# A change to a kernel

A Trainium2 kernel in Tile. Each change is traced through the code before it is run; then its result is given, and at the end why.

## The inputs

From the reference program:

~~~python
kernel_name = 'mk_conv_attn_hybrid_d2_conv_nhwc256_2e4f96'
~~~

The reference program's inputs, by name, type and shape:

~~~text
x: float32 [8, 56, 56, 256]
L0_conv_qkv_w: float32 [768, 256]
L0_conv_qkv_b: float32 [768]
L0_conv_lepe_w: float32 [256, 1, 3, 3]
L0_conv_lepe_b: float32 [256]
L0_conv_out_w: float32 [256, 256]
L0_conv_out_b: float32 [256]
L1_attn_Wq: float32 [256, 256]
L1_attn_bq: float32 [256]
L1_attn_Wk: float32 [256, 256]
L1_attn_bk: float32 [256]
L1_attn_Wv: float32 [256, 256]
L1_attn_bv: float32 [256]
L1_ffn_U_i: float32 [256, 256]
L1_ffn_V_i: float32 [256, 256]
L1_ffn_b_i: float32 [256]
L1_ffn_U_f: float32 [256, 256]
L1_ffn_V_f: float32 [256, 256]
L1_ffn_b_f: float32 [256]
L1_ffn_U_c: float32 [256, 256]
L1_ffn_V_c: float32 [256, 256]
L1_ffn_b_c: float32 [256]
L1_ffn_U_o: float32 [256, 256]
L1_ffn_V_o: float32 [256, 256]
L1_ffn_b_o: float32 [256]
~~~

## The kernel

This version passes the check below.

~~~python
from contextlib import ExitStack
import concourse.bass as bass
import concourse.tile as tile
from concourse import mybir
from concourse._compat import with_exitstack
from concourse.masks import make_identity
F32 = mybir.dt.float32
U32 = mybir.dt.uint32
AF = mybir.ActivationFunctionType
ALU = mybir.AluOpType
AX = mybir.AxisListType
PSUM = bass.MemoryType.PSUM
DRAM = bass.MemoryType.DRAM
SP = mybir.EngineType.SP
P = 128
C = 256
NWIN = 7
R = 8
W = NWIN * R
S = R * R
NREG = NWIN * NWIN
ROW = NWIN * S
N = NREG * S
HD = C // 8
TOPK = 4
KEYS = TOPK * S
ROUNDS = KEYS // 8 // 8
QB = 112
NQB = ROW // QB
NBLK = N // QB
HALO = 3
KB = QB + 2 * HALO
LINES = ROW + 2 * W
LEAD = QB + HALO
TB = 16
PRIORITY = 3000
GATES = 3
J = 4
UJ = C // J
GJ = GATES * UJ
SCALE = 1.0 / 16.0
REPLACED = -3.0e38
MASKED = -1.0e30
def _rsqrt(nc, out, var, eps, mhalf):
    nc.gpsimd.tensor_scalar(out, var, eps, None, ALU.add)
    nc.gpsimd.tensor_tensor(out, out, mhalf, ALU.pow)
def _halve(nc, t, views):
    for v in views:
        for g in (0, 2):
            w = v.rearrange("p (j g u) -> p j g u", g=GATES, u=UJ)[:, :, g, :]
            nc.vector.tensor_scalar(w, w, 0.5, None, ALU.mult)
@with_exitstack
def _layers(ctx: ExitStack, tc, a, out):
    x, xt, xh = a["x"], a["xt"], a["xh"]
    nc = tc.nc
    nb = x.shape[0]
    const = ctx.enter_context(tc.tile_pool(name="const", bufs=1))
    images_p = ctx.enter_context(tc.tile_pool(name="images", bufs=nb))
    rowp = ctx.enter_context(tc.tile_pool(name="row", bufs=2))
    keep = ctx.enter_context(tc.tile_pool(name="keep", bufs=2))
    one = ctx.enter_context(tc.tile_pool(name="one", bufs=1))
    work = ctx.enter_context(tc.tile_pool(name="work", bufs=3))
    two = ctx.enter_context(tc.tile_pool(name="two", bufs=2))
    small = ctx.enter_context(tc.tile_pool(name="small", bufs=6))
    image = ctx.enter_context(tc.tile_pool(name="image", bufs=1))
    rwork = ctx.enter_context(tc.tile_pool(name="r_work", bufs=3))
    dram = ctx.enter_context(tc.tile_pool(name="dram", bufs=1, space=DRAM))
    ps_sc = ctx.enter_context(tc.tile_pool(name="ps_sc", bufs=2, space=PSUM))
    ps_pt = ctx.enter_context(tc.tile_pool(name="ps_pt", bufs=1, space=PSUM))
    ps_av = ctx.enter_context(tc.tile_pool(name="ps_av", bufs=1, space=PSUM))
    ps_mm = ctx.enter_context(tc.tile_pool(name="ps_mm", bufs=2, space=PSUM))
    ps_r = ctx.enter_context(tc.tile_pool(name="ps_r", bufs=1, space=PSUM))
    def bank():
        return ps_mm.tile([P, 512], F32, name="mm")
    ident = const.tile([P, P + 32], F32, name="ident")
    nc.gpsimd.memset(ident, 0.0)
    make_identity(nc, ident[:, :P])
    mhalf = const.tile([P, NQB + 1], F32, name="mhalf")
    nc.vector.memset(mhalf, -0.5)
    grp = const.tile([P, P], F32, name="grp")
    nc.gpsimd.memset(grp, 0.125)
    for mult, base, step in ((1, 0, -8), (-1, 7, 8)):
        nc.gpsimd.affine_select(
            out=grp, in_=grp, compare_op=ALU.is_ge, fill=0.0, base=base,
            pattern=[[step, P // 8], [0, 8]], channel_multiplier=mult,
        )
    mask = const.tile([QB, 3, KB], F32, name="mask")
    nc.gpsimd.memset(mask, 0.0)
    for v in range(3):
        bounds = [(-1, 0, 1), (1, 2 * HALO, -1)]
        if v == 0:
            bounds.append((0, -HALO, 1))
        if v == 2:
            bounds.append((0, KB - HALO - 1, -1))
        for mult, base, step in bounds:
            nc.gpsimd.affine_select(
                out=mask[:, v, :], in_=mask[:, v, :], compare_op=ALU.is_ge, fill=MASKED,
                base=base, pattern=[[step, KB]], channel_multiplier=mult,
            )
    def load(name, shape, src):
        t = const.tile(shape, F32, name=name)
        nc.sync.dma_start(t, src)
        return t
    w0 = load("w0", [P, 2, 3 * C], a["w0t"].rearrange("(k p) o -> p k o", p=P))
    b0 = load("b0", [P, 6], a["b0c"])
    cw = load("cw", [P, 2, 9], a["lepe_w"].rearrange("(k p) t -> p k t", p=P))
    cb = load("cb", [P, 2], a["lepe_b"])
    wo = load("wo", [P, 2, C], a["wot"].rearrange("(k p) o -> p k o", p=P))
    w1 = load("w1", [P, 2, 3 * C], a["w1t"].rearrange("(k p) o -> p k o", p=P))
    b1 = load("b1", [P, 4], a["b1c"])
    wu = load("wu", [P, 2, GATES * C], a["ut"].rearrange("(k p) o -> p k o", p=P))
    bv0 = load("bv0", [QB, C], a["bv0"].to_broadcast((QB, C)))
    bo = load("bo", [QB, C], a["bo"].to_broadcast((QB, C)))
    bv1 = load("bv1", [KB, C], a["bv1"].to_broadcast((KB, C)))
    bu = load("bu", [QB, GATES * C], a["br"].to_broadcast((QB, GATES * C)))
    _halve(nc, wu, [wu[:, k, :] for k in range(2)])
    _halve(nc, bu, [bu])
    diag = const.tile([P, 2, 9, P], F32, name="diag")
    for k in range(2):
        for t in range(9):
            nc.vector.tensor_scalar(diag[:, k, t, :], ident[:, :P], cw[:, k, t : t + 1], None, ALU.mult)
    def norm_and_route(b, im):
        def chunk(p):
            xc = two.tile([P, 2, ROW], F32, name="xchunk")
            nc.sync.dma_start(
                xc, xt[b, :, p * ROW : (p + 1) * ROW].rearrange("(k q) s -> q k s", k=2)
            )
            return xc
        def stats(p):
            if p == 0:
                im["st"] = image.tile([P, 2, NWIN, 6], F32, name="gst")
                im["pool"] = image.tile([P, 2, NREG], F32, name="pool")
            xc = chunk(p)
            for k in range(2):
                nc.vector.bn_stats(im["st"][:, k, p, :], xc[:, k, :])
            nc.vector.tensor_reduce(
                im["pool"][:, :, p * NWIN : (p + 1) * NWIN],
                xc.rearrange("p k (n s) -> p k n s", s=S), AX.X, ALU.add,
            )
        def groups():
            st = im["st"]
            mv = image.tile([P, 2, 2], F32, name="gmv")
            for k in range(2):
                nc.vector.bn_aggr(mv[:, k, :], st[:, k].rearrange("p j s -> p (j s)"))
            im["gm"] = gm = images_p.tile([P, 2, 2], F32, name="gm")
            pm = bank()
            nc.tensor.matmul(pm[:, 0:2], grp, mv[:, :, 0], start=True, stop=True)
            nc.vector.tensor_copy(gm[:, 0, :], pm[:, 0:2])
            d = image.tile([P, 2], F32, name="gd")
            nc.vector.tensor_tensor(d, mv[:, :, 0], gm[:, 0, :], ALU.subtract)
            nc.vector.tensor_tensor(d, d, d, ALU.mult)
            nc.vector.tensor_tensor(d, d, mv[:, :, 1], ALU.add)
            pv = bank()
            nc.tensor.matmul(pv[:, 0:2], grp, d, start=True, stop=True)
            nc.vector.tensor_copy(gm[:, 1, :], pv[:, 0:2])
            im["rs"] = rs = images_p.tile([P, 2], F32, name="grs")
            _rsqrt(nc, rs, gm[:, 1, :], 1e-5, mhalf[:, 0:2])
        def route():
            pool = im["pool"]
            nc.vector.tensor_scalar(pool, pool, 1.0 / S, None, ALU.mult)
            normalize(im, pool)
            qk = image.tile([P, 4, NREG], F32, name="qkr")
            for m in range(4):
                pr = bank()
                for k in range(2):
                    nc.tensor.matmul(
                        pr[:, :NREG], w0[:, k, m * P : (m + 1) * P], pool[:, k, :],
                        start=(k == 0), stop=(k == 1),
                    )
                nc.scalar.activation(
                    qk[:, m, :], pr[:, :NREG], AF.Identity, bias=b0[:, m : m + 1]
                )
            pa = bank()
            for k in range(2):
                nc.tensor.matmul(
                    pa[:NREG, :NREG], qk[:, k, :], qk[:, 2 + k, :],
                    start=(k == 0), stop=(k == 1),
                )
            ar = image.tile([NREG, NREG], F32, name="ar")
            nc.vector.tensor_copy(ar, pa[:NREG, :NREG])
            top = image.tile([NREG, 8], F32, name="atop")
            im["idx"] = idx = images_p.tile([NREG, 8], U32, name="aidx")
            nc.vector.max(top, ar)
            nc.vector.max_index(idx, top, ar)
            im["kd"] = dram.tile([NREG, P, 2 * S], F32, name=f"kd{b}")
            im["vd"] = dram.tile([N, C], F32, name=f"vd{b}")
        def keys_values(p):
            xn = chunk(p)
            normalize(im, xn)
            ks = two.tile([P, NWIN, 2, S], F32, name="ks")
            for m in range(2):
                pk = bank()
                for k in range(2):
                    nc.tensor.matmul(
                        pk[:, :ROW], w0[:, k, C + m * P : C + (m + 1) * P],
                        xn[:, k, :], start=(k == 0), stop=(k == 1),
                    )
                nc.scalar.activation(
                    ks[:, :, m, :], pk[:, :ROW].rearrange("p (q s) -> p q s", s=S),
                    AF.Identity, bias=b0[:, 2 + m : 3 + m],
                )
            nc.sync.dma_start(
                im["kd"][p * NWIN : (p + 1) * NWIN].rearrange("q p s -> p q s"),
                ks.rearrange("p q k s -> p q (k s)"),
            )
            for i in range(NQB):
                pv = bank()
                for k in range(2):
                    nc.tensor.matmul(
                        pv[:QB, :C], xn[:, k, i * QB : (i + 1) * QB], w0[:, k, 2 * C :],
                        start=(k == 0), stop=(k == 1),
                    )
                vs = two.tile([QB, C], F32, name="vs")
                nc.scalar.copy(vs, pv[:QB, :C])
                nc.gpsimd.tensor_tensor(vs, vs, bv0, ALU.add)
                t0 = p * ROW + i * QB
                nc.sync.dma_start(im["vd"][t0 : t0 + QB], vs)
        return (
            [lambda p=p: stats(p) for p in range(NWIN)]
            + [groups, route]
            + [lambda p=p: keys_values(p) for p in range(NWIN)]
        )
    def normalize(im, t):
        for k in range(2):
            nc.vector.tensor_scalar(
                t[:, k, :], t[:, k, :], im["gm"][:, 0, k : k + 1], im["rs"][:, k : k + 1],
                ALU.subtract, ALU.mult,
            )
    def queries_and_lepe(b, p, im, row):
        def queries():
            row["xn"] = xn = one.tile([P, 2, LINES], F32, name="xn")
            nc.sync.dma_start(xn, xh[b, p].rearrange("(k q) s -> q k s", k=2))
            normalize(im, xn)
            row["q"] = q = rowp.tile([P, 2, ROW], F32, name="q")
            for m in range(2):
                pq = bank()
                for k in range(2):
                    nc.tensor.matmul(
                        pq[:, :ROW], w0[:, k, m * P : (m + 1) * P],
                        xn[:, k, :ROW], start=(k == 0), stop=(k == 1),
                    )
                nc.scalar.activation(
                    q[:, m, :], pq[:, :ROW], AF.Identity, bias=b0[:, m : m + 1]
                )
            row["v"] = v = rowp.tile([P, 2, R + 2, W + 2], F32, name="v")
            nc.gpsimd.memset(v[:, :, :, 0:1], 0.0)
            nc.gpsimd.memset(v[:, :, :, W + 1 :], 0.0)
            if p == 0:
                nc.gpsimd.memset(v[:, :, 0, 1 : W + 1], 0.0)
            if p == NWIN - 1:
                nc.gpsimd.memset(v[:, :, R + 1, 1 : W + 1], 0.0)
            row["sum"] = keep.tile([P, 2, R, W], F32, name="sum")
        def values(m):
            xn, v = row["xn"], row["v"]
            wv = w0[:, :, 2 * C + m * P : 2 * C + (m + 1) * P]
            bv = b0[:, 4 + m : 5 + m]
            pv = bank()
            for k in range(2):
                nc.tensor.matmul(
                    pv[:, :ROW], wv[:, k, :], xn[:, k, :ROW],
                    start=(k == 0), stop=(k == 1),
                )
            nc.scalar.activation(
                v[:, m, 1 : R + 1, 1 : W + 1].rearrange("p r (q s) -> p q r s", s=R),
                pv[:, :ROW].rearrange("p (q r s) -> p q r s", r=R, s=R),
                AF.Identity, bias=bv,
            )
            for near, lo, to in ((p - 1, ROW, 0), (p + 1, ROW + W, R + 1)):
                if not 0 <= near < NWIN:
                    continue
                ph = bank()
                for k in range(2):
                    nc.tensor.matmul(
                        ph[:, :W], wv[:, k, :], xn[:, k, lo : lo + W],
                        start=(k == 0), stop=(k == 1),
                    )
                nc.scalar.activation(v[:, m, to, 1 : W + 1], ph[:, :W], AF.Identity, bias=bv)
        def convolve(m):
            pl = bank()
            for t in range(9):
                nc.tensor.matmul(
                    pl[:, :ROW], diag[:, m, t, :],
                    row["v"][:, m, t // 3 : t // 3 + R, t % 3 : t % 3 + W],
                    start=(t == 0), stop=(t == 8),
                )
            nc.scalar.activation(
                row["sum"][:, m].rearrange("p r w -> p (r w)"), pl[:, :ROW], AF.Identity,
                bias=cb[:, m : m + 1],
            )
        return [
            queries,
            lambda: values(0),
            lambda: values(1),
            lambda: convolve(0),
            lambda: convolve(1),
        ]
    def region(n, qi, im, row):
        _, regs = nc.values_load_multi_w_load_instructions(
            im["idx"][n : n + 1, 0:TOPK], engines=[SP], min_val=0, max_val=NREG - 1,
            skip_runtime_bounds_check_because="max_index returns places in 49 columns",
        )
        kg = work.tile([P, TOPK, 2, S], F32, name="kg")
        vg = work.tile([P, 2, C], F32, name="vg")
        for j, reg in enumerate(regs):
            nc.sync.dma_start(
                kg[:, j].rearrange("p k s -> p (k s)"),
                im["kd"][bass.ds(reg, 1)].rearrange("o p s -> p (o s)"),
            )
            nc.sync.dma_start(
                vg[(j % 2) * S : (j % 2 + 1) * S, j // 2, :], im["vd"][bass.ds(reg * S, S), :]
            )
        av = ps_av.tile([P, 2, S], F32, name="av")
        for g in range(4):
            rows = slice(g * HD, (g + 1) * HD)
            sc = ps_sc.tile([P, KEYS], F32, name="sc")
            for k in range(2):
                nc.tensor.matmul(
                    sc[k * S : (k + 1) * S, :], row["q"][rows, k, qi * S : (qi + 1) * S],
                    kg[rows, :, k, :], start=True, stop=True,
                )
            top = small.tile([P, ROUNDS, 8], F32, name="top")
            left = work.tile([P, KEYS], F32, name="left")
            src = sc
            for r in range(ROUNDS):
                nc.vector.max(top[:, r, :], src)
                nc.vector.match_replace(left, top[:, r, :], src, REPLACED)
                src = left
            nmax = small.tile([P, 1], F32, name="nmax")
            nc.gpsimd.tensor_scalar(nmax, top[:, 0, 0:1], -SCALE, None, ALU.mult)
            pe = work.tile([P, KEYS], F32, name="pe")
            nc.scalar.activation(pe, sc, AF.Exp, bias=nmax, scale=SCALE)
            tot = small.tile([P, 1], F32, name="tot")
            nc.vector.scalar_tensor_tensor(
                pe, left, REPLACED, pe, ALU.is_equal, ALU.mult, accum_out=tot
            )
            inv = small.tile([P, 1], F32, name="inv")
            nc.vector.reciprocal(inv, tot)
            nc.scalar.activation(pe, pe, AF.Copy, scale=inv)
            pt = ps_pt.tile([P, 2, P], F32, name="pt")
            for jj in range(2):
                nc.tensor.transpose(pt[:, jj, :], pe[:, jj * P : (jj + 1) * P], ident[:, :P])
            pts = work.tile([P, 2, P], F32, name="pts")
            nc.scalar.copy(pts, pt)
            for k in range(2):
                for jj in range(2):
                    nc.tensor.matmul(
                        av[rows, k, :], vg[:, jj, k * P + g * HD : k * P + (g + 1) * HD],
                        pts[:, jj, k * S : (k + 1) * S], start=(jj == 0), stop=(jj == 1),
                    )
        def add():
            cols = slice(qi * R, (qi + 1) * R)
            nc.vector.tensor_tensor(
                row["sum"][:, :, :, cols], av.rearrange("p k (r s) -> p k r s", s=R),
                row["sum"][:, :, :, cols], ALU.add,
            )
        return add
    def layer_norm(i, src, mv, rs):
        xl = two.tile([QB, C], F32, name="xln")
        nc.vector.tensor_scalar(
            xl, src, mv[:, i, 0:1], rs[:, i : i + 1], ALU.subtract, ALU.mult
        )
        pt = bank()
        for k in range(2):
            nc.tensor.transpose(
                pt[:, k * QB : (k + 1) * QB], xl[:, k * P : (k + 1) * P], ident[:QB, :QB]
            )
        return pt[:, : 2 * QB].rearrange("p (k t) -> p k t", t=QB)
    def project(b, p, im, row):
        def begin():
            row["x1"] = x1 = keep.tile([QB, NQB, C], F32, name="x1")
            row["xc"] = keep.tile([P, 2, LEAD + ROW + HALO], F32, name="xc")
            row["st"] = small.tile([QB, NQB, 6], F32, name="st")
            row["mv"] = small.tile([QB, NQB, 2], F32, name="mv")
            nc.sync.dma_start(
                x1, x[b, p * ROW : (p + 1) * ROW, :].rearrange("(i t) c -> t i c", t=QB)
            )
            for i in range(NQB):
                nc.gpsimd.tensor_tensor(x1[:, i, :], x1[:, i, :], bo, ALU.add)
        def block(i):
            x1, st, mv = row["x1"], row["st"], row["mv"]
            po = bank()
            for k in range(2):
                nc.tensor.matmul(
                    po[:QB, :C],
                    row["sum"][:, k].rearrange("p r w -> p (r w)")[:, i * QB : (i + 1) * QB],
                    wo[:, k, :], start=(k == 0), stop=(k == 1),
                )
            nc.vector.tensor_tensor(x1[:, i, :], po[:QB, :C], x1[:, i, :], ALU.add)
            nc.vector.bn_stats(st[:, i, :], x1[:, i, :])
            nc.vector.bn_aggr(mv[:, i, :], st[:, i, :])
        def end():
            x1, xc, mv = row["x1"], row["xc"], row["mv"]
            rs = small.tile([QB, NQB], F32, name="rs")
            _rsqrt(nc, rs, mv[:, :, 1], 1e-5, mhalf[:QB, :NQB])
            for i in range(NQB):
                nc.scalar.copy(
                    xc[:, :, LEAD + i * QB : LEAD + (i + 1) * QB],
                    layer_norm(i, x1[:, i, :], mv, rs),
                )
            if p == 0:
                nc.gpsimd.memset(xc[:, :, LEAD - HALO : LEAD], 0.0)
            else:
                nc.gpsimd.tensor_copy(xc[:, :, :LEAD], im["xl"])
            if p == NWIN - 1:
                nc.gpsimd.memset(xc[:, :, LEAD + ROW :], 0.0)
            else:
                im["xl"] = images_p.tile([P, 2, LEAD], F32, name="xl")
                nc.gpsimd.tensor_copy(im["xl"], xc[:, :, ROW : ROW + LEAD])
        return [begin] + [lambda i=i: block(i) for i in range(NQB)] + [end]
    def window_attention(b, p, im, row):
        lo = 0 if p else 1
        hi = NQB + 1 if p == NWIN - 1 else NQB
        def queries_keys():
            xc = row["xc"]
            c0, c1 = lo * QB, hi * QB + 2 * HALO
            row["q1"] = q1 = one.tile([P, 2, LEAD + ROW], F32, name="q1")
            row["k1"] = k1 = one.tile([P, 2, LEAD + ROW + HALO], F32, name="k1")
            for off, t, a0, a1 in ((0, q1, c0 + HALO, c1 - HALO), (2, k1, c0, c1)):
                for m in range(2):
                    for f in range(a0, a1, 512):
                        g = min(f + 512, a1)
                        pq = bank()
                        for k in range(2):
                            nc.tensor.matmul(
                                pq[:, : g - f], w1[:, k, (off + m) * P : (off + m + 1) * P],
                                xc[:, k, f:g], start=(k == 0), stop=(k == 1),
                            )
                        nc.scalar.activation(
                            t[:, m, f:g], pq[:, : g - f], AF.Identity,
                            bias=b1[:, off + m : off + m + 1],
                        )
            row["t2"] = one.tile([QB, NQB + 1, C], F32, name="t2")
            row["st2"] = small.tile([QB, NQB + 1, 6], F32, name="st2")
            row["mv2"] = small.tile([QB, NQB + 1, 2], F32, name="mv2")
        def block(i):
            xc, to = row["xc"], row["t2"]
            x1 = row["x1"][:, i - 1, :] if i else im["x1l"]
            n = NQB * p + i - 1
            pv = bank()
            for k in range(2):
                nc.tensor.matmul(
                    pv[:KB, :C], xc[:, k, i * QB : i * QB + KB], w1[:, k, 2 * C :],
                    start=(k == 0), stop=(k == 1),
                )
            v1 = two.tile([KB, C], F32, name="v1")
            nc.scalar.copy(v1, pv[:KB, :C])
            nc.gpsimd.tensor_tensor(v1, v1, bv1, ALU.add)
            ps = bank()
            for k in range(2):
                nc.tensor.matmul(
                    ps[:QB, :KB], row["q1"][:, k, HALO + i * QB : HALO + (i + 1) * QB],
                    row["k1"][:, k, i * QB : i * QB + KB], start=(k == 0), stop=(k == 1),
                )
            s1 = two.tile([QB, KB], F32, name="s1")
            nc.vector.scalar_tensor_tensor(
                s1, ps[:QB, :KB], SCALE, mask[:, 0 if n == 0 else 2 if n == NBLK - 1 else 1, :],
                ALU.mult, ALU.add,
            )
            nmax = small.tile([QB, 1], F32, name="nmax1")
            nc.vector.tensor_reduce(nmax, s1, AX.X, ALU.max, negate=True)
            tot = small.tile([QB, 1], F32, name="tot1")
            nc.scalar.activation(s1, s1, AF.Exp, bias=nmax, accum_out=tot)
            inv = small.tile([QB, 1], F32, name="inv1")
            nc.vector.reciprocal(inv, tot)
            pt = bank()
            nc.tensor.transpose(pt[:KB, :QB], s1, ident[:QB, :QB])
            p1 = two.tile([KB, QB], F32, name="p1")
            nc.scalar.copy(p1, pt[:KB, :QB])
            po = bank()
            nc.tensor.matmul(po[:QB, :C], p1, v1, start=True, stop=True)
            nc.vector.scalar_tensor_tensor(
                to[:, i, :], po[:QB, :C], inv, x1, ALU.mult, ALU.add
            )
            nc.vector.bn_stats(row["st2"][:, i, :], to[:, i, :])
            nc.vector.bn_aggr(row["mv2"][:, i, :], row["st2"][:, i, :])
        def begin_gates():
            row["rs2"] = small.tile([QB, NQB + 1], F32, name="rs2")
            _rsqrt(
                nc, row["rs2"][:, lo:hi], row["mv2"][:, lo:hi, 1], 1e-5, mhalf[:QB, lo:hi]
            )
            for i in range(lo, hi):
                n = NQB * p + i - 1
                nc.sync.dma_start(t2[n][:, b, :], row["t2"][:, i, :])
            if p < NWIN - 1:
                im["x1l"] = images_p.tile([QB, C], F32, name="x1l")
                nc.gpsimd.tensor_copy(im["x1l"], row["x1"][:, NQB - 1, :])
        def gates(i):
            xl = two.tile([P, 2, QB], F32, name="xlT")
            nc.scalar.copy(xl, layer_norm(i, row["t2"][:, i, :], row["mv2"], row["rs2"]))
            gs = two.tile([QB, GATES * C], F32, name="gs")
            for f, g in ((0, 2 * C), (2 * C, 3 * C)):
                pg = bank()
                for k in range(2):
                    nc.tensor.matmul(
                        pg[:QB, : g - f], xl[:, k, :], wu[:, k, f:g],
                        start=(k == 0), stop=(k == 1),
                    )
                nc.scalar.copy(gs[:, f:g], pg[:QB, : g - f])
            nc.gpsimd.tensor_tensor(gs, gs, bu, ALU.add)
            nc.sync.dma_start(xg[NQB * p + i - 1][:, b, :], gs)
        return (
            [queries_keys]
            + [lambda i=i: block(i) for i in range(lo, hi)]
            + [begin_gates]
            + [lambda i=i: gates(i) for i in range(lo, hi)]
        )
    t2 = [dram.tile([QB, nb, C], F32, name=f"t2d{n}") for n in range(NBLK)]
    xg = [dram.tile([QB, nb, GATES * C], F32, name=f"xgd{n}") for n in range(NBLK)]
    V = load("r_v", [P, 2, GATES * C], a["vt"].rearrange("k p m -> p k m"))
    _halve(nc, V, [V[:, k, :] for k in range(2)])
    nc.vector.tensor_scalar(V, V, 0.5, None, ALU.mult)
    state = {
        "h": const.tile([P, 2, 1, nb], F32, name="r_h0"),
        "hc": const.tile([P, 2, nb], F32, name="r_hc0"),
    }
    for t in state.values():
        nc.vector.memset(t, 0.0)
    state["h"] = state["h"][:, :, 0, :]
    def compact(t):
        return t.rearrange("p (c x) -> p c x", x=32)[:, :, :nb]
    def recurrence(blk):
        n, lo = divmod(blk * TB, QB)
        own = {}
        def begin():
            own["gin"] = gin = rwork.tile([P, GATES * C], F32, name="r_gin", bufs=2)
            own["res"] = res = rwork.tile([P, C], F32, name="r_res", bufs=2)
            own["hs"] = rwork.tile([P, 2, TB, nb], F32, name="r_hs", bufs=2)
            nc.sync.dma_start(gin, xg[n][lo : lo + TB].rearrange("t b g -> (t b) g"))
            nc.sync.dma_start(res, t2[n][lo : lo + TB].rearrange("t b g -> (t b) g"))
        def step(t):
            gin, hs, h, hc = own["gin"], own["hs"], state["h"], state["hc"]
            pic = ps_r.tile([P, 2 * UJ], F32, name="r_pic")
            po = ps_r.tile([P, UJ], F32, name="r_po")
            parts = ((pic, 0, 2 * UJ), (po, 2 * UJ, UJ))
            for to, f, w in parts:
                for j in range(J):
                    nc.tensor.matmul(
                        to[32 * j : 32 * j + 32, :], ident[:, nb * t : nb * t + 32],
                        gin[:, j * GJ + f : j * GJ + f + w],
                        start=True, stop=False, skip_group_check=True,
                    )
            for to, f, w in parts:
                for k in range(2):
                    for j in range(J):
                        nc.tensor.matmul(
                            to[32 * j : 32 * j + nb, :], h[:, k, :],
                            V[:, k, j * GJ + f : j * GJ + f + w],
                            start=False, stop=(k == 1), skip_group_check=True,
                        )
            tic = rwork.tile([P, 2 * UJ], F32, name="r_tic")
            nc.vector.transpose(tic, pic)
            ig = rwork.tile([P, 4, nb], F32, name="r_ig")
            nc.scalar.activation(ig, compact(tic), AF.Tanh)
            to_ = rwork.tile([P, UJ], F32, name="r_to")
            nc.vector.transpose(to_, po)
            og = rwork.tile([P, 2, nb], F32, name="r_og")
            nc.scalar.activation(og, compact(to_), AF.Tanh)
            m = rwork.tile([P, 2, nb], F32, name="r_m")
            nc.vector.scalar_tensor_tensor(
                m, ig[:, 0:2, :], 1.0, ig[:, 2:4, :], ALU.add, ALU.mult
            )
            c = rwork.tile([P, 2, nb], F32, name="r_c")
            nc.vector.scalar_tensor_tensor(c, hc, 0.5, m, ALU.mult, ALU.add)
            tch = rwork.tile([P, 2, nb], F32, name="r_tc")
            nc.scalar.activation(tch, c, AF.Tanh, scale=0.5)
            hn = hs[:, :, t, :]
            nc.vector.scalar_tensor_tensor(hn, og, 1.0, tch, ALU.add, ALU.mult)
            state["h"] = hn
            state["hc"] = hc = rwork.tile([P, 2, nb], F32, name="r_hc")
            nc.gpsimd.tensor_tensor(hc, hn, c, ALU.mult)
        def end():
            hs, res = own["hs"], own["res"]
            pt = bank()[:, : 2 * P].rearrange("p (k q) -> p k q", k=2)
            r = res.rearrange("p (j k u) -> p k j u", j=J, k=2)
            for k in range(2):
                nc.tensor.transpose(
                    pt[:, k, :], hs[:, k].rearrange("p t b -> p (t b)"), ident[:, :P]
                )
            for k in range(2):
                nc.vector.scalar_tensor_tensor(
                    r[:, k], pt[:, k, :].rearrange("p (j u) -> p j u", j=J), 0.5, r[:, k],
                    ALU.mult, ALU.add,
                )
            nc.sync.dma_start(
                out[:, blk * TB : (blk + 1) * TB, :].rearrange("b t c -> t b c"), res
            )
        return [begin] + [lambda t=t: step(t) for t in range(TB)] + [end]
    rows = [(b, p) for p in range(NWIN) for b in range(nb)]
    images = [{} for _ in range(nb)]
    state_of = [{} for _ in rows]
    def after(g):
        b, p = rows[g]
        im, row = images[b], state_of[g]
        return project(b, p, im, row) + window_attention(b, p, im, row)
    steps = []
    ready = 0
    def advance(n):
        with tc.high_priority(offset=PRIORITY):
            for s in steps[:n]:
                s()
        del steps[:n]
    norm = norm_and_route(0, images[0])
    for s in norm + queries_and_lepe(0, 0, images[0], state_of[0]):
        s()
    add = None
    for g, (b, p) in enumerate(rows):
        todo = after(g - 1) if g else []
        if p == 0 and b + 1 < nb:
            todo += norm_and_route(b + 1, images[b + 1])
        if g + 1 < len(rows):
            nb_, np_ = rows[g + 1]
            todo += queries_and_lepe(nb_, np_, images[nb_], state_of[g + 1])
        if p and b == 1:
            blocks = (NQB * p - 1) * QB // TB
            for k in range(ready, blocks):
                steps += recurrence(k)
            ready = blocks
            rate = -(-len(steps) // (NWIN * nb))
        for qi in range(NWIN):
            done = region(p * NWIN + qi, qi, images[b], state_of[g])
            if add is not None:
                add()
            add = done
            n = -(-len(todo) // (NWIN - qi))
            for s in todo[:n]:
                s()
            todo = todo[n:]
            if steps:
                advance(rate)
    add()
    for s in after(len(rows) - 1):
        s()
    for k in range(ready, N // TB):
        steps += recurrence(k)
    advance(len(steps))
def _body(tc, a, out):
    _layers(tc, a, out)
def _layout(i):
    import numpy as np
    i = {k: np.asarray(v) for k, v in i.items()}
    x = i["x"]
    b = x.shape[0]
    regions = x.reshape(b, NWIN, R, NWIN, R, C).transpose(0, 5, 1, 3, 2, 4)
    u, v, bg = (
        np.stack([np.atleast_2d(i[f"L1_ffn_{n}_{g}"]) for g in "ico"], 1) for n in "UVb"
    )
    u, v, bg = (
        w.reshape(-1, GATES, J, UJ).transpose(0, 2, 1, 3).reshape(-1, GATES * C)
        for w in (u, v, bg)
    )
    v = v.reshape(J, 2, 32, GATES * C).transpose(1, 0, 2, 3).reshape(2, P, GATES * C)
    cm = x.transpose(0, 3, 1, 2)
    xh = np.zeros((b, NWIN, C, LINES), np.float32)
    xh[..., :ROW] = regions.reshape(b, C, NWIN, ROW).transpose(0, 2, 1, 3)
    for p in range(NWIN):
        if p:
            xh[:, p, :, ROW : ROW + W] = cm[:, :, p * R - 1, :]
        if p < NWIN - 1:
            xh[:, p, :, ROW + W :] = cm[:, :, (p + 1) * R, :]
    a = {
        "xt": regions.reshape(b, C, N),
        "xh": xh,
        "x": x.reshape(b, N, C),
        "w0t": i["L0_conv_qkv_w"].T,
        "b0c": i["L0_conv_qkv_b"].reshape(6, P).T,
        "bv0": i["L0_conv_qkv_b"][None, 2 * C :],
        "lepe_w": i["L0_conv_lepe_w"].reshape(C, 9),
        "lepe_b": i["L0_conv_lepe_b"].reshape(2, P).T,
        "wot": i["L0_conv_out_w"].T,
        "bo": i["L0_conv_out_b"][None],
        "w1t": np.concatenate([i["L1_attn_W" + n].T for n in "qkv"], 1),
        "b1c": np.concatenate([i["L1_attn_bq"], i["L1_attn_bk"]]).reshape(4, P).T,
        "bv1": i["L1_attn_bv"][None],
        "ut": u,
        "vt": v,
        "br": bg,
    }
    return {k: np.ascontiguousarray(v) for k, v in a.items()}
def kernel(**inputs):
    import concourse.bacc as bacc
    from concourse.bass_utils import run_bass_kernel_spmd
    arrays = _layout(inputs)
    nc = bacc.Bacc("TRN2", target_bir_lowering=False, num_devices=1)
    aps = {
        n: nc.dram_tensor(n, v.shape, mybir.dt.from_np(v.dtype), kind="ExternalInput").ap()
        for n, v in arrays.items()
    }
    out = nc.dram_tensor("out", arrays["x"].shape, F32, kind="ExternalOutput").ap()
    with tile.TileContext(nc) as tc:
        _body(tc, aps, out)
    r = run_bass_kernel_spmd(nc, [arrays], core_ids=[0])
    return r.results[0]["out"].reshape(inputs["x"].shape)
~~~

## The check

Each version is built for the chip and then run in the instruction-level simulator with its race detector on. The run must end, and the outputs must be finite and agree with the reference within bounds. A version can fail by a data race, a semaphore race, a deadlock, NaN or inf, wrong values, a read of memory that it has not written, or a refusal by the build. The simulator fills memory that was never written with NaN and refuses most reads of bytes that still belong to an earlier tile. Tile gives a tile its slot at its first write; tiles of one tag take their slots in the order in which the code first writes them, while other ready work may be reordered; a deadlock over slots is found when the kernel is built. The race detector takes semaphore waits and drains, with what follows from them, as order. Queue order serves between TensorE's matmuls and transposes, except in the row-tile case below; on another engine it does not order a compute instruction's write after an earlier compute instruction's read, whatever the distance. It also counts as data races, when nothing orders them, two engines on one PSUM bank and 32-partition quadrant, reads included; two matmuls from different row tiles of one tiling mode into one bank and quadrant; and two Pool instructions in which different Q7 cores both read or both write the same 16 partitions, the cores being counted from each operand's start partition. A wait on an engine's compute instruction covers its earlier compute instructions. Most reads of SBUF or PSUM bytes last written under another tensor's name are refused, padding included.

## Change 1, to the kernel above

~~~diff
--- before.py
+++ after.py
@@ -33,6 +33,8 @@
 LINES = ROW + 2 * W
 LEAD = QB + HALO
 TB = 16
+XB = 8
+SLOTS = 4
 PRIORITY = 3000
 GATES = 3
 J = 4
@@ -72,9 +74,8 @@
     ps_r = ctx.enter_context(tc.tile_pool(name="ps_r", bufs=1, space=PSUM))
     def bank():
         return ps_mm.tile([P, 512], F32, name="mm")
-    ident = const.tile([P, P + 32], F32, name="ident")
-    nc.gpsimd.memset(ident, 0.0)
-    make_identity(nc, ident[:, :P])
+    ident = const.tile([P, P], F32, name="ident")
+    make_identity(nc, ident)
     mhalf = const.tile([P, NQB + 1], F32, name="mhalf")
     nc.vector.memset(mhalf, -0.5)
     grp = const.tile([P, P], F32, name="grp")
@@ -118,7 +119,7 @@
     diag = const.tile([P, 2, 9, P], F32, name="diag")
     for k in range(2):
         for t in range(9):
-            nc.vector.tensor_scalar(diag[:, k, t, :], ident[:, :P], cw[:, k, t : t + 1], None, ALU.mult)
+            nc.vector.tensor_scalar(diag[:, k, t, :], ident, cw[:, k, t : t + 1], None, ALU.mult)
     def norm_and_route(b, im):
         def chunk(p):
             xc = two.tile([P, 2, ROW], F32, name="xchunk")
@@ -338,7 +339,7 @@
             nc.scalar.activation(pe, pe, AF.Copy, scale=inv)
             pt = ps_pt.tile([P, 2, P], F32, name="pt")
             for jj in range(2):
-                nc.tensor.transpose(pt[:, jj, :], pe[:, jj * P : (jj + 1) * P], ident[:, :P])
+                nc.tensor.transpose(pt[:, jj, :], pe[:, jj * P : (jj + 1) * P], ident)
             pts = work.tile([P, 2, P], F32, name="pts")
             nc.scalar.copy(pts, pt)
             for k in range(2):
@@ -497,7 +498,10 @@
                     )
                 nc.scalar.copy(gs[:, f:g], pg[:QB, : g - f])
             nc.gpsimd.tensor_tensor(gs, gs, bu, ALU.add)
-            nc.sync.dma_start(xg[NQB * p + i - 1][:, b, :], gs)
+            nc.sync.dma_start(
+                xg[NQB * p + i - 1][:, b].rearrange("j t g -> t j g"),
+                gs.rearrange("t (j g) -> t j g", g=GJ),
+            )
         return (
             [queries_keys]
             + [lambda i=i: block(i) for i in range(lo, hi)]
@@ -505,7 +509,7 @@
             + [lambda i=i: gates(i) for i in range(lo, hi)]
         )
     t2 = [dram.tile([QB, nb, C], F32, name=f"t2d{n}") for n in range(NBLK)]
-    xg = [dram.tile([QB, nb, GATES * C], F32, name=f"xgd{n}") for n in range(NBLK)]
+    xg = [dram.tile([J, nb, QB, GJ], F32, name=f"xgd{n}") for n in range(NBLK)]
     V = load("r_v", [P, 2, GATES * C], a["vt"].rearrange("k p m -> p k m"))
     _halve(nc, V, [V[:, k, :] for k in range(2)])
     nc.vector.tensor_scalar(V, V, 0.5, None, ALU.mult)
@@ -516,30 +520,51 @@
     for t in state.values():
         nc.vector.memset(t, 0.0)
     state["h"] = state["h"][:, :, 0, :]
+    gins = [const.tile([P, XB, GJ], F32, name=f"r_gin{i}") for i in range(2)]
+    for t in gins:
+        nc.gpsimd.memset(t, 0.0)
+    pics = ps_r.tile([P, SLOTS, 2 * UJ], F32, name="r_pic")
+    pos = ps_r.tile([P, SLOTS, UJ], F32, name="r_po")
+    for t in (pics, pos):
+        t = t.rearrange("p s u -> p (s u)")
+        nc.tensor.matmul(
+            t, gins[0].rearrange("p t g -> p (t g)")[:, :P], wu[:, 0, : t.shape[1]],
+            start=True, stop=True, skip_group_check=True,
+        )
+    made = {"tokens": 0, "loaded": 0, "pic": 0, "po": 0}
+    def load_terms(end):
+        while made["loaded"] < min(end, made["tokens"]):
+            t = made["loaded"]
+            n, lo = divmod(t, QB)
+            for j in range(J):
+                nc.sync.dma_start(
+                    gins[t // XB % 2][32 * j : 32 * j + nb], xg[n][j, :, lo : lo + XB, :]
+                )
+            made["loaded"] += XB
+    def place_terms(end, name):
+        to, f, w = {"pic": (pics, 0, 2 * UJ), "po": (pos, 2 * UJ, UJ)}[name]
+        while made[name] < min(end, made["loaded"]):
+            t = made[name]
+            gin, s = gins[t // XB % 2], t % SLOTS
+            nc.scalar.copy(to[:, s : s + 2, :], gin[:, t % XB : t % XB + 2, f : f + w])
+            made[name] += 2
     def compact(t):
         return t.rearrange("p (c x) -> p c x", x=32)[:, :, :nb]
     def recurrence(blk):
         n, lo = divmod(blk * TB, QB)
         own = {}
         def begin():
-            own["gin"] = gin = rwork.tile([P, GATES * C], F32, name="r_gin", bufs=2)
             own["res"] = res = rwork.tile([P, C], F32, name="r_res", bufs=2)
             own["hs"] = rwork.tile([P, 2, TB, nb], F32, name="r_hs", bufs=2)
-            nc.sync.dma_start(gin, xg[n][lo : lo + TB].rearrange("t b g -> (t b) g"))
             nc.sync.dma_start(res, t2[n][lo : lo + TB].rearrange("t b g -> (t b) g"))
         def step(t):
-            gin, hs, h, hc = own["gin"], own["hs"], state["h"], state["hc"]
-            pic = ps_r.tile([P, 2 * UJ], F32, name="r_pic")
-            po = ps_r.tile([P, UJ], F32, name="r_po")
-            parts = ((pic, 0, 2 * UJ), (po, 2 * UJ, UJ))
-            for to, f, w in parts:
-                for j in range(J):
-                    nc.tensor.matmul(
-                        to[32 * j : 32 * j + 32, :], ident[:, nb * t : nb * t + 32],
-                        gin[:, j * GJ + f : j * GJ + f + w],
-                        start=True, stop=False, skip_group_check=True,
-                    )
-            for to, f, w in parts:
+            hs, h, hc = own["hs"], state["h"], state["hc"]
+            at = blk * TB + t
+            load_terms(at // XB * XB + 2 * XB)
+            for name in ("pic", "po"):
+                place_terms(at + 1, name)
+            pic, po = pics[:, at % SLOTS, :], pos[:, at % SLOTS, :]
+            for to, f, w in ((pic, 0, 2 * UJ), (po, 2 * UJ, UJ)):
                 for k in range(2):
                     for j in range(J):
                         nc.tensor.matmul(
@@ -547,6 +572,7 @@
                             V[:, k, j * GJ + f : j * GJ + f + w],
                             start=False, stop=(k == 1), skip_group_check=True,
                         )
+            place_terms(at + 3, "pic")
             tic = rwork.tile([P, 2 * UJ], F32, name="r_tic")
             nc.vector.transpose(tic, pic)
             ig = rwork.tile([P, 4, nb], F32, name="r_ig")
@@ -563,6 +589,7 @@
             nc.vector.scalar_tensor_tensor(c, hc, 0.5, m, ALU.mult, ALU.add)
             tch = rwork.tile([P, 2, nb], F32, name="r_tc")
             nc.scalar.activation(tch, c, AF.Tanh, scale=0.5)
+            place_terms(at + 3, "po")
             hn = hs[:, :, t, :]
             nc.vector.scalar_tensor_tensor(hn, og, 1.0, tch, ALU.add, ALU.mult)
             state["h"] = hn
@@ -574,7 +601,7 @@
             r = res.rearrange("p (j k u) -> p k j u", j=J, k=2)
             for k in range(2):
                 nc.tensor.transpose(
-                    pt[:, k, :], hs[:, k].rearrange("p t b -> p (t b)"), ident[:, :P]
+                    pt[:, k, :], hs[:, k].rearrange("p t b -> p (t b)"), ident
                 )
             for k in range(2):
                 nc.vector.scalar_tensor_tensor(
@@ -615,6 +642,7 @@
             for k in range(ready, blocks):
                 steps += recurrence(k)
             ready = blocks
+            made["tokens"] = (NQB * p - 1) * QB
             rate = -(-len(steps) // (NWIN * nb))
         for qi in range(NWIN):
             done = region(p * NWIN + qi, qi, images[b], state_of[g])
@@ -630,6 +658,7 @@
     add()
     for s in after(len(rows) - 1):
         s()
+    made["tokens"] = N
     for k in range(ready, N // TB):
         steps += recurrence(k)
     advance(len(steps))
~~~

### Trace

1. The diff, in order.
   - Constants `XB = 8`, `SLOTS = 4`.
   - `ident` shrinks to [128,128], its outer memset goes; `diag` and the two transposes use it whole.
   - `gates` stores `gs` through a rearranged view; `xg` becomes [4, nb, 112, 192].
   - New const tiles `r_gin0`, `r_gin1` of [128, 8, 192], memset to 0.
   - `r_pic` and `r_po` become single PSUM tiles of four slots, with a priming matmul each.
   - New `load_terms`, `place_terms` and the `made` counters.
   - `step` drops the identity matmuls and its per-step PSUM tiles; ScalarE copies place the gate terms.
   - `made["tokens"]` is set at `b == 1` and at the end.

2. Identity. The only reader of columns 128..159 was `ident[:, nb * t : nb * t + 32]`, which is removed. Every other reader uses `[:, :P]`, the whole tile, or `[:QB, :QB]`. Could the missing memset leave NaN? That memset covered the full width for the sake of the 32 extra columns; `make_identity` produces the 128×128 part, and its body is not printed. It is the helper that builds the matrix, so nothing printed points to a gap.

3. Value of nb. The old gin tile took `(t b)` of 16 tokens onto 128 partitions, and `hs` is transposed as `(t b)` against a 128-wide identity, so nb = 8.

4. Space. The gins add 2·8·192·4 = 12288 B; the old `r_gin` gave back 6144 B and ident 128 B, for a growth of 6016 B. Rough totals in bytes: const 57064, images 16384, row 16448, keep 24448, one 18688, work 21504, two 30272, small 4224, image 1888, r_work 7744. The sum is about 198700 against about 212992 usable, leaving over 13 KiB. PSUM: `r_pic` is 4·128·4 = 2048 B, exactly one bank; `r_po` is 1024 B, one bank. Banks are 2+1+1+2+2 = 8. Both fit.

5. Data layout through DRAM. `gs` columns are ordered (j, gate, u) with GJ = 192, since `_layout` transposes to J, GATES, UJ. The store sends `gs[t, j*192+g]` to `xg[n][j, b, t, g]`; both sides have shape [112, 4, 192]. The load takes `xg[n][j, :, lo:lo+8, :]`, shape [8, 8, 192], into `gins[...][32j : 32j+8]`, also [8, 8, 192]. Partition 32j+b therefore holds the terms of image b in unit group j. The old identity matmul put row `nb*t+b` at `to[32j+b]`, columns `j*GJ+f..`: the same placement.

6. Does an 8-token load cross a DRAM block? 112/8 = 14, so lo is at most 104 and lo+8 is at most 112. No crossing.

7. Priming. `gins[0]...[:, :P]` is zero and 128 columns wide; `wu[:, 0, :512]` and `wu[:, 0, :256]` lie inside 768 columns and are loaded and finite. Output is 128×512 fp32, one bank, then 128×256. Zero times finite is zero, and `start=True` clears and then sets the bits of every column used in all four quadrants.

8. Accumulation. Does a recurrence matmul with `start=False` add to ScalarE-written data? The Trainium skill's PSUM page says ScalarE writes neither set nor clear the bits, and a matmul without first_mm adds where the bit is set. Could another `start=True` hit these banks? Both tiles come from `ps_r` once and live to the end, so no other tile shares the bank, and no later matmul into them uses start. The bits stay set; k=0 and k=1 both add onto the copied term. Closed.

9. Slots by hand, for pic.
   - Step 0: `place_terms(1)` writes slots 0,1, made 2; matmuls go into slot 0; `place_terms(3)` writes slots 2,3, made 4.
   - Step 1: both calls do nothing, 4 < 4 being false.
   - Step 2: matmuls go into slot 2; `place_terms(5)` writes terms 4,5 to slots 0,1, whose transposes belong to steps 0 and 1, traced earlier.
   - Step 4: term 4 is in slot 0; terms 6,7 then go to slots 2,3, last read at step 3.
   For po the early placement comes after `nc.vector.transpose(to_, po)`, with the same counts. No live slot is overwritten.

10. Gin double buffer. Step 0 loads tokens 0..15. Step 8 asks for end 24 and loads 16..23 into buffer 0. Are terms 0..7 already placed? Step 6 ends with `place_terms(9)`, taking made to 10 for both names. Yes; the DMA write after those ScalarE reads is a tracked dependency on a named tile. A copy at t%8 = 6 reads tokens 6,7 and stays inside.

11. Phase boundary. At p=1, tokens = 3·112 = 336, and blocks = 21 give steps 0..335. Loads stop at 336 (42 chunks). Step 332 places 334,335, made 336; step 334 is capped by loaded. Step 336 runs only after tokens has grown: it loads 336..351, buffers 0 and 1 holding fully placed terms, and `place_terms(337)` fills slots 0,1 before its matmuls. The last phase has N = 3136, a multiple of 8, so steps 3134 and 3135 stop cleanly.

12. Is `xg` written, in program order, before tokens admits it? Row (7, p-1) runs its `after` during g of (0, p), and tokens is raised at (1, p). Row p-1 stores n up to 4p-2, that is 4p-1 blocks. This matches. The final raise comes after the last `after`.

13. PSUM bank sharing. ScalarE now writes the bank that TensorE writes and VectorE reads, in other slots. Could a copy into slots 0,1 overlap the transpose of slot 2? Both touch one tensor, and the framework orders any same-bank pair of two engines within a tensor. The chain is copy, matmuls, early copy, transpose, next matmuls. All recurrence matmuls use K=128 and differ only in column tile, so no row-tile conflict arises.

14. Unwritten reads. `nc.vector.transpose(tic, pic)` reads all 128 partitions, while the matmuls write 8 per quadrant. The copy writes all 128, its padding rows coming from the gin memset; loads touch only rows 32j..32j+7. Nothing is NaN or stale.

15. Operands. ScalarE fp32 copies into PSUM of [128, 2, 128] and [128, 2, 64] are allowed; memsets on Pool are in SBUF; DMAs touch only SBUF and DRAM.

16. Deadlock. The persistent tiles never wait for a slot, and each load depends only on work traced earlier, such as placements and stores. Removing per-step PSUM tiles removes slot waits; data dependencies still order the bank. No cycle appears.

17. Weighing. No fault was found. The riskiest access is the `start=False` matmul onto ScalarE-written slots, closed by the priming `start=True, stop=True` matmuls over whole persistent tiles; next is the same-bank copy, closed by same-tensor bank ordering. The forecast is a pass.

Verdict before the run: it passes the check (chance of passing: 90 in 100).

### Result

The version passed the check.

## Why change 1 passed

A near version produced NaN or inf:

~~~text
NonfiniteError: xgd3_219 has 1536 nan elements, 12.5%
~~~

From that version to this one (the hunks that bear on the fault; 2 others are left out):

~~~diff
--- before.py
+++ after.py
@@ -532,13 +532,21 @@
             start=True, stop=True, skip_group_check=True,
         )
-    def load_terms(t):
-        n, lo = divmod(t, QB)
-        for j in range(J):
-            nc.sync.dma_start(
-                gins[t // XB % 2][32 * j : 32 * j + nb], xg[n][j, :, lo : lo + XB, :]
-            )
-    def place_terms(t, to, f, w):
-        gin, s = gins[t // XB % 2], t % SLOTS
-        nc.scalar.copy(to[:, s : s + 2, :], gin[:, t % XB : t % XB + 2, f : f + w])
+    made = {"tokens": 0, "loaded": 0, "pic": 0, "po": 0}
+    def load_terms(end):
+        while made["loaded"] < min(end, made["tokens"]):
+            t = made["loaded"]
+            n, lo = divmod(t, QB)
+            for j in range(J):
+                nc.sync.dma_start(
+                    gins[t // XB % 2][32 * j : 32 * j + nb], xg[n][j, :, lo : lo + XB, :]
+                )
+            made["loaded"] += XB
+    def place_terms(end, name):
+        to, f, w = {"pic": (pics, 0, 2 * UJ), "po": (pos, 2 * UJ, UJ)}[name]
+        while made[name] < min(end, made["loaded"]):
+            t = made[name]
+            gin, s = gins[t // XB % 2], t % SLOTS
+            nc.scalar.copy(to[:, s : s + 2, :], gin[:, t % XB : t % XB + 2, f : f + w])
+            made[name] += 2
     def compact(t):
         return t.rearrange("p (c x) -> p c x", x=32)[:, :, :nb]
@@ -553,6 +561,7 @@
             hs, h, hc = own["hs"], state["h"], state["hc"]
             at = blk * TB + t
-            if at % XB == 0 and at + XB < N:
-                load_terms(at + XB)
+            load_terms(at // XB * XB + 2 * XB)
+            for name in ("pic", "po"):
+                place_terms(at + 1, name)
             pic, po = pics[:, at % SLOTS, :], pos[:, at % SLOTS, :]
             for to, f, w in ((pic, 0, 2 * UJ), (po, 2 * UJ, UJ)):
@@ -634,11 +640,8 @@
         if p and b == 1:
             blocks = (NQB * p - 1) * QB // TB
-            if not ready:
-                load_terms(0)
-                place_terms(0, pics, 0, 2 * UJ)
-                place_terms(0, pos, 2 * UJ, UJ)
             for k in range(ready, blocks):
                 steps += recurrence(k)
             ready = blocks
+            made["tokens"] = (NQB * p - 1) * QB
             rate = -(-len(steps) // (NWIN * nb))
         for qi in range(NWIN):
@@ -656,4 +659,5 @@
     for s in after(len(rows) - 1):
         s()
+    made["tokens"] = N
     for k in range(ready, N // TB):
         steps += recurrence(k)
~~~

The place most easily broken is the phase boundary, where the recurrence prefetches gate terms that `gates` has not stored. At p = 1, 21 blocks give steps 0 to 335. The near version calls `load_terms(at + XB)` whenever `at % XB == 0`, so step 328 loads tokens 336 to 343 from `xg[3]`.

Step 328 is entry 20·18 + 9 = 369 of 378. At rate 7 it falls in `advance` call 52 from zero, which is row (0, 2), qi = 3. That call follows 12 of row (7, 1)'s steps; its `gates(0)`, which stores image 7's part of `xg[3]`, is the 13th. One image in eight is unwritten: 8·192 = 1536 of 8·8·192 = 12288 elements, or 12.5%, as the message says.

The passing version loads only `while made["loaded"] < min(end, made["tokens"])`. At step 328, `end` is 344 but `tokens` is 336, all loaded since step 320. `made["tokens"]` grows at (1, p), after row (7, p-1) has traced its gates, and to N after the last `after`. The rule is the check's: unwritten memory is NaN. Dependencies come only from accesses already traced, so a read traced before its write cannot wait for it. Accumulation rests on the priming matmuls and the PSUM page's bit rule.

On a chip. No chip run of this version is shown, and a pass in the simulator leaves that open.

The trace in hindsight. Steps 11 and 12 decided it: the cap at 336 and the order of stores before `tokens` grows. Step 4 has two wrong addends. "one 18688" is 4480 + 4512 + 4544 + 5120 = 18656. "const 57064" is 57088 with 32-byte padding. The true sum is 198656, so the 13 KiB margin stands. Step 13 gives "copy, matmuls, early copy, transpose" for both tiles; this holds for `pics`, while for `pos` the early copy follows the transpose, as step 9 says. Step 2 rested on the unprinted body of `make_identity`; the pass settles that doubt for the simulator. It also settles there the build's acceptance of the space and of the persistent PSUM tiles.

To carry over. When a change prefetches across work issued in phases, find the last step of each phase that issues a load and check that every token it loads was stored earlier in program order, for every image.
